# A change to a kernel

A Trainium2 kernel in Tile for eight cores. Each change is traced through the code before it is run; then its result is given, and at the end why.

## The inputs

From the reference program:

~~~python
kernel_name = 'mk_adj_ffn_d1_adj_512_6ccd2b'
~~~

The reference program's inputs, by name, type and shape, before any split over the cores:

~~~text
x: bfloat16 [3327, 512]
adj: bfloat16 [3327, 3327]
L0_gnn_w: bfloat16 [512, 512]
L0_ffn_gw1: bfloat16 [512, 256]
L0_ffn_gb1: bfloat16 [256]
L0_ffn_gw2: bfloat16 [256, 8]
L0_ffn_gb2: bfloat16 [8]
L0_ffn_we1: bfloat16 [8, 512, 1024]
L0_ffn_be1: bfloat16 [8, 1024]
L0_ffn_we2: bfloat16 [8, 1024, 512]
L0_ffn_be2: bfloat16 [8, 512]
~~~

## The kernel

This version passes the check below.

~~~python
import concourse.bass as bass
import concourse.tile as tile
from concourse import mybir
from concourse.libnrt import PhysicalAddress, get_dma_mask_from_physical, logical_to_physical_core_id
BF = mybir.dt.bfloat16
F32 = mybir.dt.float32
U32 = mybir.dt.uint32
I32 = mybir.dt.int32
AF = mybir.ActivationFunctionType
OP = mybir.AluOpType
AX = mybir.AxisListType
ET = mybir.EngineType
N = 3327
D = 512
T = 416
P4 = 104
NC26 = 26
E = 8
H = 1024
NS = 208
NMIN = 40
WARM0 = 6
WARM1 = 2
WARM2 = 6
G8 = [list(range(8))]
ORDER = list(range(8))
def input_shard_spec():
    return {}
def kernel(tc, ins, outs):
    from contextlib import ExitStack
    nc = tc.nc
    x, adj, gw = ins["x"], ins["adj"], ins["L0_gnn_w"]
    gw1, gb1, gw2, gb2 = (ins["L0_ffn_" + n] for n in ("gw1", "gb1", "gw2", "gb2"))
    we1, be1, we2, be2 = (ins["L0_ffn_" + n] for n in ("we1", "be1", "we2", "be2"))
    out = outs[0]
    pid = nc.partition_id()
    sh = nc.snap((pid + 7) // 8, min_val=0, max_val=1)
    base = nc.snap(pid * T - (pid + 7) // 8, min_val=0, max_val=N - T)
    with ExitStack() as st:
        st.enter_context(tc.manual_schedule(engines={ET.SP, ET.PE, ET.DVE, ET.Activation, ET.Pool}))
        cst = st.enter_context(tc.sbuf_pool(name="cst", bufs=1))
        wpool = st.enter_context(tc.sbuf_pool(name="wpool", bufs=1))
        pk = st.enter_context(tc.sbuf_pool(name="pk", bufs=1))
        psp = st.enter_context(tc.psum_pool(name="psp", bufs=1))
        BK = [psp.tile([128, 512], F32, name=f"bk{i}")[:] for i in range(8)]
        def B(b, p, n):
            return BK[b][0:p, 0:n]
        def Bh(b, p, n):
            return BK[b][0:p, :].bitcast(BF)[:, 0:n]
        W01 = wpool.tile([128, 2, 8192], BF, name="W01")
        We = {0: W01[:, 0, :], 1: W01[:, 1, :]}
        for e in range(2, 8):
            We[e] = wpool.tile([128, 8192], BF, name=f"We{e}")[:]
        W1 = {e: We[e][:, 0:4096].rearrange("p (c n) -> p c n", c=4) for e in range(E)}
        W2 = {e: We[e][:, 4096:8192].rearrange("p (c n) -> p c n", c=8) for e in range(E)}
        A = [We[4 + k // 2][0:P4, (k % 2) * 4096:(k % 2) * 4096 + N + 1] for k in range(4)]
        def xt(c, p0=0, p1=128):
            return We[6 + c // 13][p0:p1, (c % 13) * 512:(c % 13) * 512 + 512]
        ph = ExitStack()
        pa = ph.enter_context(tc.sbuf_pool(name="pa", bufs=1))
        tmp = ph.enter_context(tc.sbuf_pool(name="tmp", bufs=2))
        nc.scalar.preload_act_table_set("natural_log_exp_and_others")
        adjv = adj[bass.ds(base, T), :].rearrange("(p k) c -> p k c", k=4)
        xo = pk.tile([P4, 4, D], BF, name="xo")
        nc.sync.dma_start(out=xo[:], in_=x[bass.ds(base, T), :].rearrange("(p k) c -> p k c", k=4))
        for k in range(4):
            nc.gpsimd.memset(A[k][:, 0:1], 0.0)
        nc.sync.dma_start(out=A[0][:, 1:N + 1], in_=adjv[:, 0, :])
        for k in range(1, 4):
            nc.sync.dma_start(out=A[k][:, 1:1664], in_=adjv[:, k, 0:1663])
            nc.sync.dma_start(out=A[k][:, 1664:N + 1], in_=adjv[:, k, 1663:N])
        brow = pa.tile([66, 128], BF, name="brow")
        nc.scalar.dma_start(out=brow[0:64, :], in_=be1[:, :].rearrange("e (c p) -> (e c) p", p=128))
        nc.scalar.dma_start(out=brow[64:66, :], in_=gb1[:].rearrange("(c p) -> c p", p=128))
        xv = x[25:N, :].rearrange("(p c) d -> p (c d)", c=26)
        xl = x[0:25, :].rearrange("(p c) d -> p (c d)", p=1)
        nc.scalar.dma_start(out=We[6][0:1, 512:13 * 512], in_=xl[:, 0:12 * 512])
        ones = cst.tile([128, 128], BF, name="ones")
        nc.vector.memset(ones[:], 1.0)
        ident = cst.tile([128, 128], BF, name="ident")
        nc.gpsimd.affine_select(out=ident[:], in_=ones[:], pattern=[[-1, 128]], base=0,
                                channel_multiplier=1, compare_op=OP.is_equal, fill=0.0)
        one1 = cst.tile([128, 1], F32, name="one1")
        nc.vector.memset(one1[:], 1.0)
        eps1 = cst.tile([128, 1], F32, name="eps1")
        nc.vector.memset(eps1[:], 1e-5)
        nhalf = cst.tile([128, 1], F32, name="nhalf")
        nc.gpsimd.memset(nhalf[:], -0.5)
        zw = cst.tile([128, 512], BF, name="zw")
        nc.vector.memset(zw[:], 0.0)
        zero = zw[:, 0:128]
        nc.vector.memset(xt(0, 0, 1), 0.0)
        hks = pk.tile([128, 4, 4 * NS + P4], BF, name="hks")
        nc.vector.memset(hks[:, :, 4 * NS:4 * NS + P4], 0.0)
        onef = pa.tile([P4, 128], F32, name="onef")
        nc.vector.memset(onef[:], 1.0)
        nc.scalar.dma_start(out=We[7][0:1, 0:13 * 512], in_=xl[:, 12 * 512:25 * 512])
        def loadx(c0, c1):
            w0 = (c0 % 13) * 512
            nc.sync.dma_start(out=We[6 + c0 // 13][1:128, w0:w0 + (c1 - c0) * 512], in_=xv[:, c0 * 512:c1 * 512])
        loadx(0, 4)
        loadx(4, 8)
        loadx(8, 10)
        g2 = pa.tile([128, 2, 8], BF, name="g2")
        b2row = pa.tile([1, 8], BF, name="b2row")
        be2s = pk.tile([128, D], BF, name="be2s")
        nc.gpsimd.memset(be2s[:], 0.0)
        cT = pk.tile([128, 4, P4], BF, name="cT")
        nc.gpsimd.memset(cT[:], 0.0)
        wg = pa.tile([128, 4, D], BF, name="wg")
        g1 = pa.tile([128, 4, 256], BF, name="g1")
        sel = cst.tile([128, 2], F32, name="sel")
        nc.gpsimd.iota(sel[:], pattern=[[1, 2]], base=-1, channel_multiplier=0, allow_small_or_imprecise_dtypes=True)
        tt = cst.tile([P4, 4], F32, name="tt")
        nc.gpsimd.iota(tt[:], pattern=[[1, 4]], base=0, channel_multiplier=4, allow_small_or_imprecise_dtypes=True)
        i17 = cst.tile([P4, 17], F32, name="i17")
        nc.gpsimd.iota(i17[:], pattern=[[26, 17]], base=0, channel_multiplier=0, allow_small_or_imprecise_dtypes=True)
        i26 = cst.tile([P4, 26], F32, name="i26")
        nc.gpsimd.iota(i26[:], pattern=[[1, 26]], base=0, channel_multiplier=0, allow_small_or_imprecise_dtypes=True)
        iota8 = cst.tile([P4, 8], F32, name="iota8")
        nc.gpsimd.iota(iota8[:], pattern=[[1, 8]], base=0, channel_multiplier=0, allow_small_or_imprecise_dtypes=True)
        tri = cst.tile([128, 128], BF, name="tri")
        nc.gpsimd.affine_select(out=tri[:], in_=ones[:], pattern=[[1, 128]], base=0,
                                channel_multiplier=-1, compare_op=OP.is_gt, fill=0.0)
        iotas = cst.tile([128, NS], BF, name="iotas")
        nc.gpsimd.iota(iotas[:], pattern=[[1, NS]], base=0, channel_multiplier=0,
                       allow_small_or_imprecise_dtypes=True)
        shv = cst.tile([128, 1], F32, name="shv")
        nc.vector.tensor_copy(shv[:], sel[:, bass.ds(sh, 1)])
        nc.vector.tensor_scalar(out=tt[:], in0=tt[:], scalar1=shv[0:P4, 0:1], scalar2=None, op0=OP.subtract)
        ge = cst.tile([P4, 4, 17], F32, name="ge")
        Lq = cst.tile([P4, 4, 16], F32, name="Lq")
        qv = cst.tile([P4, 4], F32, name="qv")
        Rc = cst.tile([P4, 4, 26], F32, name="Rc")
        for k in range(4):
            nc.vector.tensor_scalar(out=ge[:, k, :], in0=i17[:], scalar1=tt[:, k:k + 1], scalar2=None, op0=OP.is_le)
        nc.vector.tensor_tensor(out=Lq[:], in0=ge[:, :, 0:16], in1=ge[:, :, 1:17], op=OP.subtract)
        nc.vector.tensor_reduce(out=qv[:], in_=ge[:, :, 1:17], axis=AX.X, op=OP.add)
        nc.vector.scalar_tensor_tensor(out=qv[:], in0=qv[:], scalar=-26.0, in1=tt[:], op0=OP.mult, op1=OP.add)
        for k in range(4):
            nc.vector.tensor_scalar(out=Rc[:, k, :], in0=i26[:], scalar1=qv[:, k:k + 1], scalar2=None, op0=OP.is_equal)
        mv = pa.tile([P4, 2, 2], F32, name="mv")
        nm = pa.tile([P4, 4], F32, name="nm")
        rv = pa.tile([P4, 4], F32, name="rv")
        vr = pa.tile([P4, 4], F32, name="vr")
        for k in range(2):
            bs = pa.tile([P4, 6], F32, name=f"bs{k}")
            nc.vector.bn_stats(out=bs[:], in_=xo[:, k, :])
            nc.vector.bn_aggr(out=mv[:, k, :], in_=bs[:])
        junk = We[3][0:P4, 0:D]
        for k in range(2, 4):
            nc.scalar.activation(out=junk, in_=xo[:, k, :], func=AF.Identity, scale=-1.0 / D, accum_out=nm[:, k:k + 1])
            nc.scalar.activation(out=junk, in_=xo[:, k, :], func=AF.Square, bias=nm[:, k:k + 1],
                                 accum_out=vr[:, k:k + 1])
        Rr = pa.tile([P4, 4, 26, 2], F32, name="Rr")
        def rstd():
            nc.scalar.activation(out=rv[:, 0:2], in_=mv[:, :, 1], func=AF.Ln, bias=eps1[0:P4, :])
            nc.scalar.activation(out=rv[:, 2:4], in_=vr[:, 2:4], func=AF.Ln, bias=eps1[0:P4, :], scale=1.0 / D)
            nc.scalar.activation(out=rv[:], in_=rv[:], func=AF.Exp, scale=-0.5)
        def relay():
            nc.gpsimd.tensor_scalar(out=nm[:, 0:2], in0=mv[:, :, 0], scalar1=-1.0, scalar2=None, op0=OP.mult)
            nc.gpsimd.tensor_tensor(out=nm[:], in0=nm[:], in1=rv[:], op=OP.mult)
            for t, v in ((0, rv), (1, nm)):
                nc.gpsimd.tensor_tensor(out=Rr[:, :, :, t], in0=Rc[:],
                                        in1=v[:].rearrange("p (k o) -> p k o", o=1).broadcast_to([P4, 4, 26]), op=OP.mult)
        atc = ExitStack()
        atp = atc.enter_context(tc.sbuf_pool(name="atp", bufs=1, side="right"))
        AT = [atp.tile([128, NC26, 2, P4], BF, name=f"AT{h}")[:] for h in range(2)]
        GR = [(k, c0, c1) for k in range(4) for (c0, c1) in ((0, 9), (9, 18), (18, 26))]
        degp = pa.tile([P4, 8], F32, name="degp")
        dv = pk.tile([P4, 4], F32, name="dv")
        so = pa.tile([P4, 4, 2], F32, name="so")
        loc = pa.tile([16, 52], F32, name="loc")
        stj = pa.tile([128, NC26, 2], F32, name="stj")
        bT = pk.tile([128, 66], F32, name="bT")
        def ptv(i):
            k, c0, c1 = GR[i]
            return Bh((0, 1, 2, 3, 6, 7, 0, 1, 2, 3, 6, 7)[i], 128, (c1 - c0) * P4).rearrange("p (c t) -> p c t", t=P4)
        def trans(i):
            k, c0, c1 = GR[i]
            Av = A[k].rearrange("p (q c) -> p q c", c=26)
            pt = ptv(i)
            for c in range(c0, c1):
                nc.tensor.transpose(pt[:, c - c0, :], Av[:, :, c], ident[0:P4, 0:P4])
        def evac(i, eng):
            k, c0, c1 = GR[i]
            o = AT[k // 2][:, c0:c1, k % 2, :]
            if eng == "v":
                nc.vector.tensor_copy(o, ptv(i))
            else:
                nc.scalar.copy(o, ptv(i))
        def rowsum(k, a, b, col):
            nc.vector.tensor_scalar(out=We[2][0:P4, a:b], in0=A[k][:, a:b], scalar1=1.0, scalar2=None, op0=OP.mult,
                                    op1=OP.add, accum_out=degp[:, col:col + 1])
        def warm(n, b):
            for _ in range(n):
                nc.tensor.matmul(B(b, 128, 512), lhsT=zero, rhs=zw[:], start=True, stop=True)
        def dsend():
            nc.scalar.activation(out=dv[:, 0:3], in_=degp[:, 0:3], func=AF.Ln, bias=one1[0:P4, :])
            nc.scalar.activation(out=dv[:, 3:4], in_=degp[:, 7:8], func=AF.Ln, bias=degp[:, 3:4])
            nc.scalar.activation(out=dv[:], in_=dv[:], func=AF.Exp, scale=-0.5)
            nc.vector.tensor_tensor(out=Rr[:], in0=Rr[:],
                                    in1=dv[:].rearrange("p (k a b) -> p k a b", a=1, b=1).broadcast_to([P4, 4, 26, 2]),
                                    op=OP.mult)
            pq = B(5, 16, 52)
            for k in range(4):
                nc.tensor.matmul(pq, lhsT=Lq[:, k, :], rhs=Rr[:, k].rearrange("p a b -> p (a b)"),
                                 start=(k == 0), stop=(k == 3))
            nc.vector.tensor_copy(loc[:], pq)
        rstd()
        relay()
        rowsum(0, 0, N + 1, 0)
        for i in range(3):
            trans(i)
            evac(i, "s")
        rowsum(1, 0, 1664, 1)
        rowsum(1, 1664, N + 1, 5)
        for i in range(3, 6):
            trans(i)
            evac(i, "s")
        rowsum(2, 0, 1664, 2)
        rowsum(2, 1664, N + 1, 6)
        trans(6)
        evac(6, "s")
        trans(7)
        trans(8)
        rowsum(3, 0, 1664, 3)
        nc.vector.tensor_tensor(out=degp[:, 1:3], in0=degp[:, 1:3], in1=degp[:, 5:7], op=OP.add)
        nc.vector.tensor_scalar(out=degp[:, 3:4], in0=degp[:, 3:4], scalar1=1.0, scalar2=None, op0=OP.add)
        rowsum(3, 1664, N + 1, 7)
        trans(9)
        warm(WARM0, 4)
        dsend()
        trans(10)
        trans(11)
        evac(7, "s")
        evac(8, "s")
        evac(9, "v")
        nc.vector.memset(xt(10, 32, 33)[:, 0:2], 0.0)
        loadx(10, 13)
        loadx(13, 17)
        loadx(17, 22)
        loadx(22, 26)
        nc.sync.dma_start(out=wg[:], in_=gw[:, :].rearrange("(c p) n -> p c n", p=128))
        nc.sync.dma_start(out=g1[:], in_=gw1[:, :].rearrange("(c p) n -> p c n", p=128))
        nc.sync.dma_start(out=g2[:], in_=gw2[:, :].rearrange("(c p) n -> p c n", p=128))
        nc.sync.dma_start(out=b2row[:], in_=gb2[:].rearrange("(o n) -> o n", o=1))
        nc.sync.dma_start(out=be2s[0:8], in_=be2[:, :])
        evac(10, "s")
        evac(11, "s")
        pb = Bh(4, 128, 66)
        nc.tensor.transpose(pb, brow[:], ident[0:66, 0:66])
        nc.scalar.copy(bT[:], pb)
        warm(WARM1, 5)
        stf = stj[:].rearrange("p a b -> p (a b)")
        with tc.collective(replica_groups=G8, shared_outs=[stf], sems=1) as cc:
            (recv,) = cc.sems
            inc = cc.remote_dma_broadcast_einops(stf, loc[:], remote_sem=recv, repeat="R q f -> S (R q) f")
            cc.wait_inc(recv, inc, acquire=[stf])
        def loadw(e):
            nc.sync.dma_start(out=W1[e], in_=we1[e, :, :].rearrange("(c p) n -> p c n", p=128))
            nc.sync.dma_start(out=W2[e], in_=we2[e, :, :].rearrange("(c p) n -> p c n", p=128))
        for e in range(6):
            loadw(e)
        nc.gpsimd.tensor_tensor(out=so[:, :, 0], in0=dv[:], in1=rv[:], op=OP.mult)
        nc.gpsimd.tensor_tensor(out=so[:, :, 1], in0=dv[:], in1=nm[:], op=OP.mult)
        xso = [We[6 + k // 3][0:P4, 6656 + (k % 3) * 512:6656 + (k % 3) * 512 + 512] for k in range(4)]
        for k in range(4):
            nc.gpsimd.tensor_scalar(out=xso[k], in0=xo[:, k, :], scalar1=so[:, k, 0:1],
                                    scalar2=so[:, k, 1:2], op0=OP.mult, op1=OP.add)
        for c in range(NC26):
            if c % 4 == 3:
                nc.scalar.activation(out=xt(c), in_=xt(c), func=AF.Identity,
                                     bias=stj[:, c, 1:2], scale=stj[:, c, 0:1])
            else:
                nc.vector.tensor_scalar(out=xt(c), in0=xt(c), scalar1=stj[:, c, 0:1],
                                        scalar2=stj[:, c, 1:2], op0=OP.mult, op1=OP.add)
        x1 = pk.tile([P4, 4, D], F32, name="x1")
        CT = pk.tile([P4, 4, 2, P4], BF, name="CT")
        cbf = pk.tile([P4, 4, 8], BF, name="cbf")
        wv = pk.tile([P4, 4], BF, name="wv")
        idw = pk.tile([P4, 4, P4 + 1], BF, name="idw")
        ws = pk.tile([P4, 4, 2], F32, name="ws")
        s12 = pk.tile([P4, 2, 4], F32, name="s12")
        rows = [pk.tile([1, 32], I32, name=f"row{h}") for h in range(2)]
        mT = pa.tile([128, 4, T], BF, name="mT")
        hk = pa.tile([P4, 4, D], BF, name="hk")
        hT = pa.tile([128, 4, 4, P4], BF, name="hT")
        mx = pa.tile([P4, 4, 8], F32, name="mx")
        mi = pa.tile([P4, 4, 8], U32, name="mi")
        mif = pa.tile([P4, 4, 2], F32, name="mif")
        m1 = pa.tile([P4, 4, 8], BF, name="m1")
        gt = pa.tile([P4, 4, 8], BF, name="gt")
        cats = [pa.tile([P4, 4, 8], BF, name=f"cat{h}") for h in range(2)]
        MMo = pa.tile([P4, 2, 8], BF, name="MMo")
        sl = pa.tile([P4, 8], F32, name="sl")
        Gk = pa.tile([P4, 4, NS], BF, name="Gk")
        G1 = pa.tile([P4, 4, NS], BF, name="G1")
        gT1 = pa.tile([128, 4, 2, P4], BF, name="gT1")
        bs2 = pa.tile([P4, 4, 6], F32, name="bs2")
        mvk = pa.tile([P4, 4, 2], F32, name="mvk")
        r2 = pa.tile([P4, 4], F32, name="r2")
        exs = {}
        def MM(k):
            return cats[k // 2][:, 3, :] if k % 2 == 0 else MMo[:, k // 2, :]
        def mTe(k):
            for dc in range(4):
                o, i = mT[:, dc, k * P4:(k + 1) * P4], BK[4 * (k // 2) + dc][:, (k % 2) * P4:(k % 2 + 1) * P4]
                if dc < 2:
                    nc.scalar.copy(o, i)
                else:
                    nc.vector.tensor_copy(o, i)
        def mmx(k):
            for dc in range(4):
                nc.tensor.matmul(B((0, 1, 0, 7)[k], P4, D), lhsT=mT[:, dc, k * P4:(k + 1) * P4], rhs=wg[:, dc, :],
                                 start=(dc == 0), stop=(dc == 3))
        def exR(k):
            nc.scalar.activation(out=x1[:, k, :], in_=B((0, 1, 0, 7)[k], P4, D), func=AF.Relu, scale=dv[:, k:k + 1])
        def exA(k):
            exs[k] = tmp.tile([P4, D], F32, name="ex")
            nc.scalar.activation(out=exs[k][:], in_=B((0, 1, 0, 7)[k], P4, D), func=AF.Exp, scale=dv[:, k:k + 1])
            if k < 3:
                exR(k)
        def elV(k, part=None):
            if part != 1:
                nc.vector.scalar_tensor_tensor(out=x1[:, k, :], in0=exs[k][:], scalar=1.0, in1=x1[:, k, :],
                                               op0=OP.min, op1=OP.add)
            if part != 0:
                nc.vector.tensor_tensor(out=x1[:, k, :], in0=x1[:, k, :], in1=xo[:, k, :], op=OP.add)
        def bnV(k):
            nc.vector.bn_stats(out=bs2[:, k, :], in_=x1[:, k, :])
            nc.vector.bn_aggr(out=mvk[:, k, :], in_=bs2[:, k, :])
        def rsA(k):
            nc.scalar.activation(out=r2[:, k:k + 1], in_=mvk[:, k, 1:2], func=AF.Ln, bias=eps1[0:P4, :])
            nc.scalar.activation(out=r2[:, k:k + 1], in_=r2[:, k:k + 1], func=AF.Exp, scale=-0.5)
        def rsP(k):
            nc.gpsimd.tensor_scalar(out=r2[:, k:k + 1], in0=mvk[:, k, 1:2], scalar1=1e-5, scalar2=None, op0=OP.add)
            nc.gpsimd.tensor_tensor(out=r2[:, k:k + 1], in0=r2[:, k:k + 1], in1=nhalf[0:P4, :], op=OP.pow)
        def hV(k):
            nc.vector.tensor_scalar(out=hk[:, k, :], in0=x1[:, k, :], scalar1=mvk[:, k, 0:1], scalar2=r2[:, k:k + 1],
                                    op0=OP.subtract, op1=OP.mult)
        def trh(k):
            pt = Bh(2 + k % 2, 128, 4 * P4).rearrange("p (c t) -> p c t", c=4)
            for dc in range(4):
                nc.tensor.transpose(pt[:, dc, :], hk[:, k, dc * 128:(dc + 1) * 128], ident[0:P4, 0:P4])
            nc.scalar.copy(hT[:, k], pt)
        def gate(k):
            pg = B(k % 2 if k < 2 else k, 128, 2 * P4).rearrange("p (c t) -> p c t", c=2)
            for hc in range(2):
                for dc in range(4):
                    nc.tensor.matmul(pg[:, hc, :], lhsT=g1[:, dc, hc * 128:(hc + 1) * 128], rhs=hT[:, k, dc, :],
                                     start=(dc == 0), stop=(dc == 3))
            nc.scalar.activation(out=gT1[:, k, 0, :], in_=pg[:, 0, :], func=AF.Relu, bias=bT[:, 64:65])
            nc.vector.tensor_scalar(out=gT1[:, k, 1, :], in0=pg[:, 1, :], scalar1=bT[:, 65:66], scalar2=0.0,
                                    op0=OP.add, op1=OP.max)
        def logit(k):
            lg = B(2 + k % 2, P4, 8)
            for hc in range(2):
                nc.tensor.matmul(lg, lhsT=gT1[:, k, hc, :], rhs=g2[:, hc, :], start=(hc == 0), stop=False)
            nc.tensor.matmul(lg, lhsT=ones[0:1, 0:P4], rhs=b2row[:], start=False, stop=True)
            nc.vector.max(out=mx[:, k, :], in_=lg)
            nc.vector.max_index(out=mi[:, k, :], in_max=mx[:, k, :], in_values=lg)
            nc.vector.tensor_copy(mif[:, k, :], mi[:, k, 0:2])
            i1, i2 = mif[:, k, 0:1], mif[:, k, 1:2]
            nc.vector.tensor_scalar(out=m1[:, k, :], in0=iota8[:], scalar1=i1, scalar2=None, op0=OP.is_equal)
            nc.vector.tensor_scalar(out=gt[:, k, :], in0=iota8[:], scalar1=i1, scalar2=None, op0=OP.is_gt)
            nc.vector.scalar_tensor_tensor(out=MM(k), in0=iota8[:], scalar=i2, in1=m1[:, k, :],
                                           op0=OP.is_equal, op1=OP.add)
            nc.vector.scalar_tensor_tensor(out=cats[k // 2][:, 1 + k % 2, :], in0=iota8[:], scalar=i2, in1=gt[:, k, :],
                                           op0=OP.is_gt, op1=OP.add)
            if k % 2:
                nc.vector.tensor_tensor(out=cats[k // 2][:, 0, :], in0=cats[k // 2][:, 3, :], in1=MM(k), op=OP.add)
        def rowT(h):
            nc.tensor.matmul(B(2, 1, 40)[:, 8:40], lhsT=ones[0:P4, 0:1], rhs=cats[h][:].rearrange("p a b -> p (a b)"),
                             start=True, stop=True)
        def rowE(h):
            prow = B(2, 1, 40)[:, 8:40]
            nc.vector.tensor_scalar(out=rows[h][:, 0:8], in0=prow[:, 0:8], scalar1=float(NMIN), scalar2=None, op0=OP.max)
            nc.vector.tensor_copy(rows[h][:, 8:32], prow[:, 8:32])
        def slots(k):
            slot = B(2 + k % 2, P4, 8)
            nc.tensor.matmul(slot, lhsT=tri[0:P4, 0:P4], rhs=MM(k), start=True, stop=False)
            nc.tensor.matmul(slot, lhsT=ones[0:P4, 0:P4], rhs=cats[k // 2][:, 1 + k % 2, :], start=False, stop=True)
            for j in range(2):
                nc.vector.scalar_tensor_tensor(out=sl[:], in0=iota8[:], scalar=mif[:, k, j:j + 1], in1=slot,
                                               op0=OP.is_equal, op1=OP.mult, accum_out=s12[:, j, k:k + 1])
            nc.vector.tensor_scalar(out=G1[:, k, :], in0=iotas[0:P4, :], scalar1=s12[:, 0, k:k + 1],
                                    scalar2=None, op0=OP.is_equal)
            nc.vector.scalar_tensor_tensor(out=Gk[:, k, :], in0=iotas[0:P4, :], scalar=s12[:, 1, k:k + 1],
                                           in1=G1[:, k, :], op0=OP.is_equal, op1=OP.add)
        def sortk(k, gs=(0, 1)):
            for g in (gs if isinstance(gs, tuple) else (gs,)):
                pgk = (B((g, 2 + g, 2, 3)[k], 128, 2 * NS) if k < 2 or not g else nb(0)[:, 0:2 * NS]).rearrange("p (c t) -> p c t", c=2)
                for i in range(2):
                    dc = 2 * g + i
                    nc.tensor.matmul(pgk[:, i, :], lhsT=hk[:, k, dc * 128:(dc + 1) * 128], rhs=Gk[:, k, :],
                                     start=True, stop=True)
                if k >= 2 or g == k:
                    nc.scalar.copy(hks[:, 2 * g:2 * g + 2, k * NS:(k + 1) * NS], pgk)
                else:
                    nc.vector.tensor_copy(hks[:, 2 * g:2 * g + 2, k * NS:(k + 1) * NS], pgk)
        why = "two k groups of 104 tokens, 208 slots each"
        regs = {}
        def ldregs(h):
            def ld(eng, a, b, mx_):
                return nc.values_load_multi_w_load_instructions(rows[h][:, a:b], engines=[eng], min_val=0, max_val=mx_,
                                                                skip_runtime_bounds_check_because=why)[1]
            regs[ET.PE, h] = ld(ET.PE, 0, 8, NS)
            regs[ET.Activation, h] = ld(ET.Activation, 0, 8, NS)
            for e0 in (0, 4):
                nc.tensor.move_shape([nc.tensor.shape_register(h * 8 + e) for e in range(e0, e0 + 4)],
                                     [[(1, regs[ET.PE, h][e])] for e in range(e0, e0 + 4)])
                nc.scalar.move_shape([nc.scalar.shape_register(h * 8 + e) for e in range(e0, e0 + 4)],
                                     [[(1, regs[ET.Activation, h][e])] for e in range(e0, e0 + 4)])
            for eng in (ET.Pool, ET.DVE):
                v = ld(eng, 8, 32, NS)
                for e in range(E):
                    for k in (0, 1):
                        regs[eng, "off", 2 * h + k, e] = 0 if e == 0 else v[8 * k + e]
                    regs[eng, "pos", 2 * h, e] = 0
                    regs[eng, "pos", 2 * h + 1, e] = nc.s_assert_within(v[16 + e], 0, P4,
                                                                        skip_runtime_bounds_check_because=why)
        def lastregs():
            for what, c, m in (("off", 23, NS), ("pos", 31, P4)):
                v = nc.values_load_multi_w_load_instructions(rows[1][:, c:c + 1], engines=[ET.Activation], min_val=0,
                                                             max_val=m, skip_runtime_bounds_check_because=why)[1]
                regs[ET.Activation, what, 3, 7] = v[0] if isinstance(v, (list, tuple)) else v
        def seg(eng, what, k, e):
            v = regs[eng, what, k, e]
            return slice(0, P4) if isinstance(v, int) else bass.ds(v, P4)
        UNITS = [(0, 0), (0, 1), (0, 2), (0, 3), (0, 4), (0, 5), (1, 0), (1, 1), (0, 6), (1, 2), (0, 7), (1, 3),
                 (1, 4), (1, 5), (1, 6), (1, 7)]
        pfn = [0, 0]
        def nb(u):
            pfn[0] += 1
            return BK[(4, 5, 0, 1)[pfn[0] % 4]]
        def xb():
            pfn[1] += 1
            return BK[2 + pfn[1] % 2]
        yv = [BK[6 + i][:, 0:2 * NS].rearrange("p (c t) -> p c t", c=2) for i in range(2)]
        def gather(u):
            h, e = UNITS[u]
            for k in (2 * h, 2 * h + 1):
                nc.gpsimd.tensor_copy(hTe[u % 3][:, :, seg(ET.Pool, "pos", k, e)],
                                      hks[:, :, k * NS:k * NS + NS + P4][:, :, seg(ET.Pool, "off", k, e)])
        def F(u, a=0, b=8):
            h, e = UNITS[u]
            te, se = nc.tensor.shape_register(h * 8 + e), nc.scalar.shape_register(h * 8 + e)
            for hc in range(a, b):
                pf = nb(u)[:, 0:NS]
                for dc in range(4):
                    nc.tensor.matmul(pf.shape_from_register(te), lhsT=W1[e][:, dc, hc * 128:(hc + 1) * 128],
                                     rhs=hTe[u % 3][:, dc, :].shape_from_register(te),
                                     start=(dc == 0), stop=(dc == 3))
                nc.scalar.activation(out=gTb[u % 2][:, hc, :].shape_from_register(se),
                                     in_=pf.shape_from_register(se),
                                     func=AF.Gelu, bias=bT[:, e * 8 + hc:e * 8 + hc + 1])
        def S(u, g, part=(0, 1, 2, 3)):
            h, e = UNITS[u]
            te = nc.tensor.shape_register(h * 8 + e)
            for i in (i for i in (0, 1) if i in part):
                dc = 2 * g + i
                for hc in range(8):
                    nc.tensor.matmul(yv[g][:, i, :].shape_from_register(te),
                                     lhsT=W2[e][:, hc, dc * 128:(dc + 1) * 128],
                                     rhs=gTb[u % 2][:, hc, :].shape_from_register(te),
                                     start=(hc == 0), stop=(hc == 7))
            for k in (2 * h, 2 * h + 1):
                if 2 + k % 2 not in part:
                    continue
                nc.vector.tensor_copy(yk[k][:, 2 * g:2 * g + 2, seg(ET.DVE, "off", k, e)],
                                      yv[g][:, :, seg(ET.DVE, "pos", k, e)])
        for h in range(2):
            b0 = 4 * h
            hooks = {}
            if h == 1:
                mTe(0)
                mTe(1)
                hooks = {2: lambda: (mmx(0), exA(0)),
                         3: lambda: (mmx(1), exA(1), elV(0), bnV(0), rsA(0), elV(1), hV(0), bnV(1), rsA(1), hV(1)),
                         13: lambda: trh(0), 16: lambda: gate(0), 17: lambda: trh(1), 19: lambda: logit(0),
                         20: lambda: gate(1), 21: lambda: slots(0), 22: lambda: logit(1), 24: lambda: sortk(0),
                         25: lambda: rowT(0)}
            for c in range(NC26):
                for dc in range(4):
                    nc.tensor.matmul(BK[b0 + dc][:, 0:NS], lhsT=xt(c)[:, dc * 128:(dc + 1) * 128],
                                     rhs=AT[h][:, c].rearrange("p a b -> p (a b)"),
                                     start=(c == 0), stop=(c == NC26 - 1))
                if c == NC26 - 2:
                    for dc in range(4):
                        for k in range(2):
                            nc.tensor.matmul(BK[b0 + dc][:, k * P4:(k + 1) * P4],
                                             lhsT=xso[2 * h + k][:, dc * 128:(dc + 1) * 128],
                                             rhs=ident[0:P4, 0:P4], start=False, stop=False,
                                             skip_group_check=True)
                if c in hooks:
                    hooks[c]()
        atc.close()
        mp_ = st.enter_context(tc.sbuf_pool(name="moe", bufs=1, side="right", reuse_waits="tile"))
        hTe = [mp_.tile([128, 4, NS], BF, name=f"hTe{i}") for i in range(3)]
        gTb = [mp_.tile([128, 8, NS], BF, name=f"gTb{i}") for i in range(2)]
        yk = [mp_.tile([128, 4, NS + P4], BF, name=f"yk{i}") for i in range(4)]
        loadw(6)
        loadw(7)
        mTe(2)
        rowE(0)
        mTe(3)
        slots(1)
        mmx(2)
        exA(2)
        mmx(3)
        exA(3)
        sortk(1)
        elV(2)
        nc.scalar.preload_act_table(AF.Gelu)
        ldregs(0)
        gather(0)
        gather(1)
        bnV(2)
        rsP(2)
        warm(WARM2, 6)
        th = pa.tile([P4, 4, 8], F32, name="th")
        ex8 = pa.tile([P4, 4, 8], F32, name="ex8")
        ssum = pa.tile([P4, 4], F32, name="ssum")
        dp = pa.tile([P4, 4], F32, name="dp")
        cm = pa.tile([P4, 8], F32, name="cm")
        w1f = pa.tile([P4, 4], F32, name="w1f")
        def wa():
            nc.vector.tensor_tensor(out=ex8[:], in0=mx[:], in1=mx[:, :, 0:1].broadcast_to([P4, 4, 8]), op=OP.subtract)
        def wlast():
            nc.vector.tensor_scalar(out=w1f[:], in0=dp[:], scalar1=-0.5, scalar2=0.5, op0=OP.mult, op1=OP.add)
            nc.vector.tensor_scalar(out=idw[:, :, P4], in0=dp[:], scalar1=-0.5, scalar2=0.5, op0=OP.mult, op1=OP.add)
            nc.vector.tensor_copy(wv[:], dp[:])
        wb = [lambda: nc.scalar.activation(out=th[:], in_=ex8[:], func=AF.Tanh, scale=0.5),
              lambda: nc.vector.tensor_scalar(out=ex8[:], in0=th[:], scalar1=-1.0, scalar2=1.0, op0=OP.mult, op1=OP.add),
              lambda: nc.vector.reciprocal(out=ex8[:], in_=ex8[:]),
              lambda: nc.vector.scalar_tensor_tensor(out=ex8[:], in0=th[:], scalar=1.0, in1=ex8[:], op0=OP.add,
                                                     op1=OP.mult),
              lambda: nc.vector.tensor_reduce(out=ssum[:], in_=ex8[:], axis=AX.X, op=OP.add),
              lambda: nc.vector.reciprocal(out=ssum[:], in_=ssum[:]),
              lambda: nc.vector.scalar_tensor_tensor(out=dp[:], in0=ex8[:, :, 1], scalar=-1.0, in1=ssum[:], op0=OP.add,
                                                     op1=OP.mult),
              lambda: nc.scalar.activation(out=dp[:], in_=dp[:], func=AF.Tanh, scale=-0.5), wlast]
        def wd(ks):
            for k in ks:
                nc.vector.tensor_scalar(out=cm[:], in0=m1[:, k, :], scalar1=dp[:, k:k + 1], scalar2=None, op0=OP.mult)
                nc.vector.scalar_tensor_tensor(out=cbf[:, k, :], in0=MM(k), scalar=w1f[:, k:k + 1], in1=cm[:],
                                               op0=OP.mult, op1=OP.add)
        def idws():
            for k in range(4):
                nc.gpsimd.tensor_copy(idw[:, k, 0:P4], ident[0:P4, 0:P4])
        def nbh(p, n):
            return xb()[0:p, :].bitcast(BF)[:, 0:n]
        def ct(k):
            pct = xb()[0:P4, 0:2 * P4 + 2].rearrange("p (s t) -> p s t", s=2)
            for s in range(2):
                sl_ = slice(s * P4, (s + 1) * P4)
                nc.tensor.matmul(pct[:, s, :], lhsT=Gk[:, k, sl_], rhs=idw[:, k, :], start=True, stop=True)
                nc.tensor.matmul(pct[:, s, P4:P4 + 1], lhsT=G1[:, k, sl_], rhs=wv[:, k:k + 1], start=False, stop=True,
                                 skip_group_check=True)
            nc.vector.tensor_copy(CT[:, k], pct[:, :, 0:P4])
            nc.vector.tensor_copy(ws[:, k, :], pct[:, :, P4])
        def cts():
            pc = nbh(8, 4 * P4).rearrange("p (k t) -> p k t", k=4)
            for k in range(4):
                nc.tensor.transpose(pc[:, k, :], cbf[:, k, :], ident[0:P4, 0:P4])
            nc.vector.tensor_copy(cT[0:8], pc)
        yrs = {}
        def back(k):
            yrs[k] = pcs.tile([P4, 2, D], BF, name="yr")
            for s in range(2):
                pt2 = Bh(2 + s, P4, D)
                for dc in range(4):
                    nc.tensor.transpose(pt2[:, dc * 128:(dc + 1) * 128], yk[k][:, dc, s * P4:(s + 1) * P4], ident[:])
                if s == 0:
                    nc.scalar.mul(yrs[k][:, 0, :], pt2, ws[:, k, 0:1])
                else:
                    nc.vector.tensor_scalar(out=yrs[k][:, 1, :], in0=pt2, scalar1=ws[:, k, 1:2], scalar2=None,
                                            op0=OP.mult)
        pos_ = {}
        def pre(k):
            pos_[k] = nb(15)[0:P4, :]
            nc.tensor.matmul(pos_[k], lhsT=cT[:, k, :], rhs=be2s[:], start=True, stop=False)
        def comb(k):
            if k not in pos_:
                pre(k)
            po = pos_[k]
            for s in range(2):
                nc.tensor.matmul(po, lhsT=CT[:, k, s, :], rhs=yrs[k][:, s, :], start=False, stop=(s == 1))
            nc.vector.scalar_tensor_tensor(out=ob[:, k, :], in0=po, scalar=-1.0, in1=x1[:, k, :],
                                           op0=OP.add, op1=OP.add)
        obg = {}
        def backg(g):
            if not g:
                obg["b"] = {(2, 0): BK[2], (2, 1): BK[3], (3, 0): nb(15), (3, 1): nb(15)}
            for k in (2, 3):
                for s in range(2):
                    pt2 = obg["b"][k, s][0:P4, :].bitcast(BF)[:, g * 256:(g + 1) * 256]
                    for i in range(2):
                        nc.tensor.transpose(pt2[:, i * 128:(i + 1) * 128], yk[k][:, 2 * g + i, s * P4:(s + 1) * P4],
                                            ident[:])
                    if s == 0:
                        nc.scalar.mul(yrg[:, g, k - 2, 0, :], pt2, ws[:, k, 0:1])
                    else:
                        nc.vector.tensor_scalar(out=yrg[:, g, k - 2, 1, :], in0=pt2, scalar1=ws[:, k, 1:2],
                                                scalar2=None, op0=OP.mult)
        def preg(g):
            for k in (2, 3):
                obg[g, k] = (BK[4 + k] if g else nb(15))[0:P4, 0:256]
                nc.tensor.matmul(obg[g, k], lhsT=cT[:, k, :], rhs=be2s[:, g * 256:(g + 1) * 256], start=True, stop=False)
        def combg(g, k):
            for s in range(2):
                nc.tensor.matmul(obg[g, k], lhsT=CT[:, k, s, :], rhs=yrg[:, g, k - 2, s, :], start=False, stop=(s == 1))
            nc.vector.scalar_tensor_tensor(out=ob[:, 2 + g, (k - 2) * 256:(k - 1) * 256], in0=obg[g, k], scalar=-1.0,
                                           in1=x1[:, k, g * 256:(g + 1) * 256], op0=OP.add, op1=OP.add)
        steps = {(0, 0): lambda: (exR(3), elV(3), hV(2)), (0, 2): lambda: (gather(2), bnV(3), rsP(3)),
                 (1, 2): lambda: (trh(2), hV(3), gather(3)), (2, 0): lambda: gate(2),
                 (2, 1): lambda: trh(3), (2, 2): lambda: (logit(2), gather(4)),
                 (2, 3): lambda: gate(3), (3, 0): lambda: slots(2), (3, 1): lambda: logit(3), (3, 2): lambda: gather(5),
                 (3, 3): lambda: sortk(2), (4, 0): lambda: (slots(3), rowT(1), rowE(1)),
                 (4, 3): lambda: (sortk(3), ldregs(1), gather(6)), (5, 3): wa, (6, 1): wb[0], (6, 2): wb[1], (6, 3): wb[2],
                 (7, 0): wb[3], (7, 2): wb[5], (7, 3): wb[6], (8, 0): wb[7], (8, 2): wb[8],
                 (8, 3): lambda: wd((0,)), (9, 0): lambda: wd((1,)), (9, 1): lambda: wd((2,)), (9, 3): lambda: wd((3,)), (7, 1): lambda: (wb[4](), idws()), (10, 0): lambda: ct(0),
                 (10, 1): lambda: ct(1), (10, 3): cts, (11, 0): lambda: ct(2), (11, 1): lambda: ct(3), (12, 0): lambda: back(0),
                 (12, 2): lambda: back(1), (13, 0): lambda: comb(0), (13, 2): lambda: comb(1), (13, 3): lastregs}
        def step(u, i):
            if (u, i) in steps:
                steps[u, i]()
        for u in range(16):
            F(u, 0, 4)
            step(u, 0)
            if u:
                S(u - 1, 0)
            step(u, 1)
            F(u, 4, 8)
            step(u, 2)
            if u:
                S(u - 1, 1)
            step(u, 3)
            if 7 <= u + 2 < 16:
                gather(u + 2)
            if u == 11:
                ph.close()
                pcs = st.enter_context(tc.sbuf_pool(name="pcs", bufs=2))
                pc1 = st.enter_context(tc.sbuf_pool(name="pc1", bufs=1))
                ob = pc1.tile([P4, 4, D], BF, name="ob")
                yrg = pc1.tile([P4, 2, 2, 2, 256], BF, name="yrg")
        S(15, 0)
        preg(0)
        S(15, 1, (0,))
        backg(0)
        S(15, 1, (1, 2))
        nc.scalar.copy(yk[3][:, 2:4, seg(ET.Activation, "off", 3, 7)], yv[1][:, :, seg(ET.Activation, "pos", 3, 7)])
        for k in (2, 3):
            combg(0, k)
        backg(1)
        preg(1)
        combg(1, 2)
        combg(1, 3)
        PIECES = [(0, 512), (512, 1024), (1024, 1280), (1280, 1536), (1536, 1792), (1792, 2048)]
        obf = ob[:].rearrange("p k d -> p (k d)")
        land = W01[0:P4, :, :].rearrange("p a b -> p (a b)")
        with tc.collective(replica_groups=G8, shared_outs=[W01[:]], sems=6) as cc:
            for arm in tc.SwitchCoreId([ET.Pool], n=256):
                if arm.logical % 8 == 0:
                    cc.wait_entry_barrier(synchronizes=[W01[:]])
                lg0 = arm.logical - arm.logical % 8
                r = arm.logical % 8
                pl = [logical_to_physical_core_id(lg0 + q, arm.node_id_4, trn_type="TRN2") for q in range(8)]
                for i, (a, b) in enumerate(PIECES):
                    if r:
                        pa0 = PhysicalAddress.from_phys(pl[0])
                        cc.remote_dma(land[:, r * 2048 + a:r * 2048 + b], obf[:, a:b], remote_sem=cc.sems[i], pid=pa0.pnc,
                                      routing_id=pa0.rid, dma_engine_mask=get_dma_mask_from_physical(pl[r], pl[0]))
                    else:
                        tot = sum(bin(get_dma_mask_from_physical(pl[q], pl[0])).count("1") for q in range(1, 8))
                        cc.wait_inc(cc.sems[i], tot, acquire=[land[:, q * 2048 + a:q * 2048 + b] for q in range(1, 8)])
        lv = land.rearrange("p (r k d) -> p r k d", k=4, d=D)
        o0 = out[0:T, :].rearrange("(p k) d -> p k d", k=4)
        ov = out[T - 1:N, :].rearrange("(r p k) d -> p r k d", p=P4, k=4)
        with tc.If(pid == 0):
            for k in range(2):
                nc.sync.dma_start(out=ov[:, :, k, :], in_=lv[:, 1:8, k, :])
            nc.sync.dma_start(out=o0[:, 0:2, :], in_=ob[:, 0:2, :])
            for g in range(2):
                obv = ob[:, 2 + g, :].rearrange("p (k d) -> p k d", k=2)
                for a, b in ((0, 2),) if not g else ((0, 1),):
                    nc.scalar.dma_start(out=o0[:, 2 + a:2 + b, g * 256:(g + 1) * 256], in_=obv[:, a:b])
            for g in range(2):
                pc = lv[:, :, 2 + g, :].rearrange("p r (k d) -> p r k d", k=2)
                for k, eng in ((0, nc.sync), (1, nc.scalar)):
                    if g and k:
                        nc.scalar.dma_start(out=o0[:, 3, 256:512], in_=ob[:, 3, 256:512])
                    eng.dma_start(out=ov[:, :, 2 + k, g * 256:(g + 1) * 256], in_=pc[:, 1:8, k])
~~~

## The check

Each version is built for the chip and then run in the instruction-level simulator with its race detector on. The run must end, and the outputs must be finite and agree with the reference within bounds. A version can fail by a data race, a semaphore race, a deadlock, NaN or inf, wrong values, a read of memory that it has not written, or a refusal by the build. The simulator fills memory that was never written with NaN and refuses most reads of bytes that still belong to an earlier tile. Tile gives a tile its slot at its first write; tiles of one tag take their slots in the order in which the code first writes them, while other ready work may be reordered; a deadlock over slots is found when the kernel is built.

## Change 1, to the kernel above

~~~diff
--- before.py
+++ after.py
@@ -321,6 +321,15 @@
             nc.scalar.activation(out=exs[k][:], in_=B((0, 1, 0, 7)[k], P4, D), func=AF.Exp, scale=dv[:, k:k + 1])
             if k < 3:
                 exR(k)
+        def elU():
+            nc.vector.tensor_scalar(out=exs[3][:], in0=exs[3][:], scalar1=1.0, scalar2=-1.0, op0=OP.min, op1=OP.add)
+        def el3(part):
+            if part == 0:
+                nc.vector.scalar_tensor_tensor(out=x1[:, 3, :], in0=B(7, P4, D), scalar=dv[:, 3:4], in1=exs[3][:],
+                                               op0=OP.mult, op1=OP.max)
+            else:
+                nc.vector.scalar_tensor_tensor(out=x1[:, 3, :], in0=x1[:, 3, :], scalar=1.0, in1=xo[:, 3, :],
+                                               op0=OP.add, op1=OP.add)
         def elV(k, part=None):
             if part != 1:
                 nc.vector.scalar_tensor_tensor(out=x1[:, k, :], in0=exs[k][:], scalar=1.0, in1=x1[:, k, :],
@@ -334,8 +343,8 @@
             nc.scalar.activation(out=r2[:, k:k + 1], in_=mvk[:, k, 1:2], func=AF.Ln, bias=eps1[0:P4, :])
             nc.scalar.activation(out=r2[:, k:k + 1], in_=r2[:, k:k + 1], func=AF.Exp, scale=-0.5)
         def rsP(k):
-            nc.gpsimd.tensor_scalar(out=r2[:, k:k + 1], in0=mvk[:, k, 1:2], scalar1=1e-5, scalar2=None, op0=OP.add)
-            nc.gpsimd.tensor_tensor(out=r2[:, k:k + 1], in0=r2[:, k:k + 1], in1=nhalf[0:P4, :], op=OP.pow)
+            nc.gpsimd.tensor_scalar(out=r2[:, k:k + 1], in0=mvk[:, k, 1:2], scalar1=1e-5, scalar2=-0.5, op0=OP.add,
+                                    op1=OP.pow)
         def hV(k):
             nc.vector.tensor_scalar(out=hk[:, k, :], in0=x1[:, k, :], scalar1=mvk[:, k, 0:1], scalar2=r2[:, k:k + 1],
                                     op0=OP.subtract, op1=OP.mult)
@@ -517,6 +526,7 @@
         gather(0)
         gather(1)
         bnV(2)
+        elU()
         rsP(2)
         warm(WARM2, 6)
         th = pa.tile([P4, 4, 8], F32, name="th")
@@ -613,7 +623,7 @@
                 nc.tensor.matmul(obg[g, k], lhsT=CT[:, k, s, :], rhs=yrg[:, g, k - 2, s, :], start=False, stop=(s == 1))
             nc.vector.scalar_tensor_tensor(out=ob[:, 2 + g, (k - 2) * 256:(k - 1) * 256], in0=obg[g, k], scalar=-1.0,
                                            in1=x1[:, k, g * 256:(g + 1) * 256], op0=OP.add, op1=OP.add)
-        steps = {(0, 0): lambda: (exR(3), elV(3), hV(2)), (0, 2): lambda: (gather(2), bnV(3), rsP(3)),
+        steps = {(0, 0): lambda: (el3(0), hV(2), el3(1)), (0, 2): lambda: (gather(2), bnV(3), rsP(3)),
                  (1, 2): lambda: (trh(2), hV(3), gather(3)), (2, 0): lambda: gate(2),
                  (2, 1): lambda: trh(3), (2, 2): lambda: (logit(2), gather(4)),
                  (2, 3): lambda: gate(3), (3, 0): lambda: slots(2), (3, 1): lambda: logit(3), (3, 2): lambda: gather(5),
~~~

### Trace

1. The diff, hunk by hunk.
 - New `elU()`: VectorE, in place on `exs[3]` (tmp tile "ex", [104,512] F32), ops min then add.
 - New `el3(part)`: part 0 reads PSUM bank 7, `dv[:, 3:4]` and `exs[3]`, and writes `x1[:, 3, :]`. Part 1 reads `x1[:, 3, :]` and `xo[:, 3, :]`, and writes `x1[:, 3, :]`.
 - `rsP(k)`: two GpSimd instructions become one `tensor_scalar` with add 1e-5 then pow -0.5. `nhalf` loses its reader.
 - A call of `elU()` is placed after `bnV(2)` and before `rsP(2)`.
 - Step (0,0): `(exR(3), elV(3), hV(2))` becomes `(el3(0), hV(2), el3(1))`. No bank, tag or shape is new.

2. Does the new algebra give the same `x1[:, 3, :]`? Let z = dv·p, with p the bank 7 product. The old code forms relu(z) + min(exp(z),1), then adds xo. The new code forms e = min(exp(z),1) − 1, then max(z, e), then (·+1)+xo.
 - z = 2: old 2+1 = 3; new e = 0, max = 2, plus 1 gives 3.
 - z = −1: old 0+0.3679; new e = −0.6321, max(−1, −0.6321) = −0.6321, plus 1 gives 0.3679.
 - z = 0: old 1; new 0+1 = 1.
 Since exp(z) − 1 ≥ z for z ≤ 0, and e = 0 for z > 0, the max selects the right branch. Both carry the same offset of +1, which `combg` removes by `scalar=-1.0`. A large z that overflows exp is capped by `min` in both forms. Values agree to fp32 rounding.

3. Who writes `exs[3]` before `elU()`? `exA(3)` does, by `exs[k] = tmp.tile([P4, D], F32, name="ex")` and the Exp activation over the full [104,512]. In code order: `mmx(3)`, `exA(3)`, `sortk(1)`, `elV(2)`, `preload_act_table(AF.Gelu)`, `ldregs(0)`, gathers, `bnV(2)`, `elU()`. The dictionary entry exists, and the bytes are written in full.

4. Is the "ex" slot still this tile's? With `bufs=2`, tiles for k = 0,1,2,3 take slots 0,1,0,1. `exs[3]` reuses the slot of `exs[1]`, whose last reader `elV(1)` is in hook 3 of the second aggregation loop, long before. No fifth "ex" tile is created, and `ph.close()` comes at u == 11, well after the last read at u = 0. The slot holds.

5. Bank 7 between `mmx(3)` and the new VectorE read. `B((0, 1, 0, 7)[3], P4, D)` names bank 7 and `el3` names `B(7, P4, D)`, the same region [104,512].
 - `sortk(1)` has k = 1, so its banks are g and 2+g picks: (0,2,2,3)[1] with g = 0 uses index 1, bank 2; with g = 1 the tuple (1,3,2,3) gives bank 3. Correction of the first: the tuple for g = 0 is (0,2,2,3), index 1 is 2. Neither is 7.
 - `warm(WARM2, 6)` writes bank 6.
 - `F(0,0,4)` uses `nb`, that is banks 4,5,0,1.
 - The next writer is `S(0, 1)` through `yv[1] = BK[7]`, called at u = 1; `if u:` bars it at u = 0.
 So bank 7 still holds the product at step (0,0), the place where `exR(3)` used to read it.

6. Can ScalarE's Exp read and VectorE's read of bank 7 overlap, a bank collision? The Trainium skill (PSUM) counts even read against read by two engines on one bank × quadrant as a collision. Here `el3(0)` needs `exs[3]` from `elU()`, which needs the finished Exp, so a data chain Exp → `elU` → `el3(0)` orders them. The later PE writes of `S(0,1)` overwrite what `el3(0)` read; that is a tracked dependency on the same PSUM tile, as it was for `exR(3)`.

7. Same-engine chains on VectorE. The queue runs `bnV(2)`, `elU`, `el3(0)`, `hV(2)`, `el3(1)`, then `bnV(3)` at (0,2). The Trainium skill (VectorE) warns that the DRAIN does not make a same-engine read-after-write safe. The pairs are `elU`→`el3(0)` on `exs[3]`, `el3(0)`→`el3(1)` on `x1`, and `el3(1)`→`bnV(3)`. No line here opens a critical section, the operands are pool tiles, and semaphores for such edges are generated from access history. `manual_schedule` fixes order; it names no manual waits in this kernel, where `elV`→`bnV` rests on the same generated edges.

8. Could the new order deadlock? `elU` waits on ScalarE's `exA(3)`, which waits on `mmx(3)`, which waits on `mTe(3)`; all precede it in every queue. `el3(0)` adds no wait on the Gelus of `F(0,0,4)`, unlike the old `exR(3)` path. `hV(2)` waits on `rsP(2)` on GpSimd, which sits behind `gather(0)` and `gather(1)`; these need `ldregs(0)` and `hks`, written by `sortk(0)` and `sortk(1)`, all earlier. `S(0,1)` waits on `el3(0)`. No back edge appears.

9. Operand legality. `elU` has one SBUF input and two immediates. `el3(0)` has one PSUM tensor input, one SBUF tensor input and a [104,1] F32 pointer scalar; only one tensor is in PSUM. `el3(1)` mixes F32 and BF inputs, as `elV` part 1 did. All operands start at partition 0, so the two-input quadrant hazard does not arise. In-place `elU` overlaps exactly, element by element.

10. `rsP` with pow as second op on GpSimd: [104,1] F32, `mvk` in SBUF, `r2` in SBUF, two immediates. Result (var+1e-5)^−0.5 equals the old pair. Two-immediate `tensor_scalar` on GpSimd is used in `xso` form with pointer scalars, and pow ran there as `tensor_tensor`. Whether this exact combination builds the Trainium skill does not say; no printed line forbids it. The orphan `nhalf` is a written tile without reader, which harms nothing. `rsP(2)` and `rsP(3)` use distinct columns, and `hV(2)`, `hV(3)` read after them.

11. Forecast. The riskiest new access is VectorE's read of bank 7 in `el3(0)`; it is closed by the Exp → `elU` → `el3(0)` chain before it and by `if u:` holding `S(0,1)` back. The remaining doubt is the immediate pow on GpSimd at build. The version is expected to pass.

Verdict before the run: it passes the check (chance of passing: 85 in 100).

### Result

The version was refused by the build.

~~~text
AssertionError: tensor_scalar on nc.gpsimd: op0=add and op1=pow must each be one of bypass, add, subtract, mult, max, min, is_equal, is_gt, is_ge, is_le, is_lt, the Pool engine's TENSOR_SCALAR op set (neuron-cc: NCC_IXCG966 "Instruction engine check failed (Pool)"; a bit-vector op pair is a Vector-engine-only form there, NCC_IBIR766). not_equal and the bit-vector ops run on nc.vector.tensor_scalar; divide, pow, mod and abs_max on neither engine's tensor_scalar
~~~

## Trying a fix

Step 10 noticed the risk, a `tensor_scalar` on `nc.gpsimd` with an immediate pow, but left it open. The message settles it: `op0=add` may stay, `op1=pow` is outside the Pool engine's TENSOR_SCALAR op set. `rsP` needs its `tensor_tensor` pow against `nhalf` back; only that line pair is at fault.

~~~diff
--- before.py
+++ after.py
@@ -344,6 +344,6 @@
             nc.scalar.activation(out=r2[:, k:k + 1], in_=r2[:, k:k + 1], func=AF.Exp, scale=-0.5)
         def rsP(k):
-            nc.gpsimd.tensor_scalar(out=r2[:, k:k + 1], in0=mvk[:, k, 1:2], scalar1=1e-5, scalar2=-0.5, op0=OP.add,
-                                    op1=OP.pow)
+            nc.gpsimd.tensor_scalar(out=r2[:, k:k + 1], in0=mvk[:, k, 1:2], scalar1=1e-5, scalar2=None, op0=OP.add)
+            nc.gpsimd.tensor_tensor(out=r2[:, k:k + 1], in0=r2[:, k:k + 1], in1=nhalf[0:P4, :], op=OP.pow)
         def hV(k):
             nc.vector.tensor_scalar(out=hk[:, k, :], in0=x1[:, k, :], scalar1=mvk[:, k, 0:1], scalar2=r2[:, k:k + 1],
~~~

The restored pair is what the passing kernel used: add on `tensor_scalar`, then pow on `tensor_tensor` with `nhalf`, which is still written. No other printed `tensor_scalar` uses pow. The ELU rewrite stays and now meets the build for the first time; its ops min, add, mult and max are ordinary, and bank 7 stays untouched until `S(0, 1)`. A hidden second fault there is the remaining, small risk. Chance of passing: 91 in 100.

The patched version passed the check.

The run confirms that restoring the two-instruction `rsP` cures the fault for the check, and that the rest of the change passes with it; the patched version was not run on a chip. No order is added beyond the original pair. The fusion in `rsP` is given up. "meets the build for the first time" is false for `elU()`: its call precedes `rsP(2)`, so it was already issued when the refusal came; it holds for `el3`.

## Why change 1 failed

The rule comes from the message: both ops of a Pool `tensor_scalar` must be in that instruction's own set. It also bars this op from VectorE's `tensor_scalar`, so moving the fused form there would not have helped. The first call reached is `rsP(2)`, right after `elU()`. Before the change these lines were protected by a different instruction, `tensor_tensor`, which took the exponent as a tensor from `nhalf`; that version built.

On a chip. The build refuses this version, so no program exists and nothing reaches a chip.

The trace in hindsight. Step 10 went wrong. It reached the right line and wrote that "no printed line forbids it", closing on the absence of a rule. Its two neighbours do not carry over: the `xso` `tensor_scalar` uses only mult and add and takes two pointer scalars, so it is no example of the two-immediate form; the old `pow` was a `tensor_tensor`. The printed code held the clue: a two-op chain was split into two instructions, and a [128,1] constant `nhalf` was kept only to feed `pow` as a tensor, while every other Pool `tensor_scalar` uses mult or add. Step 11 named this doubt but ranked it below a pass.

Step 5 names the banks of `sortk(1)` rightly, though its "Correction" corrects nothing: the tuple is `(g, 2 + g, 2, 3)`, so k = 1 gives bank 2 for g = 0 and bank 3 for g = 1. Its finding that bank 7 is untouched agrees with the pass of the patched version, which keeps `el3(0)` as the change wrote it. Step 8's claim that `el3(0)` waits less than `exR(3)` has no bearing on the result.

To carry over. When a change gives a GpSimd `tensor_scalar` an op that it did not have, for instance by fusing two instructions into one, check each op against the set that this instruction accepts on Pool. An op that built in `tensor_tensor`, such as `pow`, is not thereby allowed as `op0` or `op1` of `tensor_scalar`.
